# A change to a kernel

A Trainium2 kernel in raw Bass. Each change is traced through the code before it is run; then its result is given, and at the end why.

## The inputs

From the reference program:

~~~python
kernel_name = 'mk_cond_resid_d2_seqx_r4_0b37c4'
~~~

The reference program's inputs, by name, type and shape:

~~~text
x: float32 [8, 256, 256]
cond_1024: float32 [8, 256]
L0_cond_weight: float32 [256, 256]
L1_cond_Wxz: float32 [256, 256]
L1_cond_bxz: float32 [256]
L1_cond_Whz: float32 [256, 256]
L1_cond_bhz: float32 [256]
L1_cond_Wxr: float32 [256, 256]
L1_cond_bxr: float32 [256]
L1_cond_Whr: float32 [256, 256]
L1_cond_bhr: float32 [256]
L1_cond_Wxh: float32 [256, 256]
L1_cond_bxh: float32 [256]
L1_cond_Whh: float32 [256, 256]
L1_cond_bhh: float32 [256]
L1_cond_Whq: float32 [256, 256]
L1_cond_bhq: float32 [256]
~~~

## The kernel

This version passes the check below.

~~~python
import concourse.bass as bass
from concourse import mybir
from contextlib import ExitStack
def modulated_linear_then_gru(
    nc: bass.Bass,
    x_cm: bass.AP,
    cond_cm: bass.AP,
    w_mod_cm: bass.AP,
    w_in_cm: bass.AP,
    w_rec_cm: bass.AP,
    w_out_cm: bass.AP,
    gate_bias: bass.AP,
    out_bias: bass.AP,
    out: bass.AP,
):
    fp32 = mybir.dt.float32
    bf16 = mybir.dt.bfloat16
    ALU = mybir.AluOpType
    ACT = mybir.ActivationFunctionType
    P = 128
    KC = x_cm.shape[1]
    C = P * KC
    B = cond_cm.shape[2]
    T = x_cm.shape[2] // B
    BLOCK = 16
    BC = BLOCK * B
    BODY = 2 * BLOCK
    ITERS = T // BODY
    NB = T // BLOCK
    GROUPS = 4
    GC = T * B // GROUPS
    PARTS = 3
    R, Z, G = 0, 1, 2
    EPS = 1e-8
    SCALE = float(C) ** -0.5
    ctx = ExitStack()
    with ctx:
        def sb(name, shape, dt=fp32):
            return ctx.enter_context(nc.sbuf_tensor(name, shape, dt))
        def pb(name):
            return ctx.enter_context(nc.psum_tensor(name, [P, 512], fp32))
        def sem(name):
            return ctx.enter_context(nc.semaphore(name))
        x = sb("x", [P, KC, T * B])
        x1 = sb("x1", [P, KC, (1 + NB + 1) * BC])
        cond = sb("cond", [P, KC, B])
        w_mod = sb("w_mod", [P, KC, C])
        w_in = sb("w_in", [P, 3, KC, C])
        w_rec = sb("w_rec", [P, 3, KC, C])
        w_rest = sb("w_rest", [P, 3, KC, C])
        w_part = [sb(f"w_part{i}", [P, 3, KC, C], bf16) for i in range(PARTS)]
        w_out = sb("w_out", [P, KC, C])
        bq = sb("bq", [P, KC])
        bias = sb("bias", [96, 3, C])
        bias_hi = sb("bias_hi", [96, 3, C], bf16)
        bias_rest = sb("bias_rest", [96, 3, C])
        bias_mid = sb("bias_mid", [96, 3, C], bf16)
        bias_rest2 = sb("bias_rest2", [96, 3, C])
        bias_parts = sb("bias_parts", [96, 3, C], bf16)
        ones = sb("ones", [96, BC], bf16)
        ys = sb("ys", [P, KC, B])
        ys_sq = sb("ys_sq", [P, KC, B])
        w_mod_sq = sb("w_mod_sq", [P, KC, C])
        d_sq = sb("d_sq", [P, KC, B])
        minus_half = sb("minus_half", [P, KC, B])
        d = sb("d", [P, KC, B])
        xs = sb("xs", [P, KC, T, B])
        lin = sb("lin", [P, KC, T, B])
        PART = 3 * B
        hidden = sb("hidden", [P, KC, BODY, PARTS * PART])
        r_hidden = sb("r_hidden", [P, KC, PARTS, B])
        r_gate = sb("r_gate", [P, KC, B])
        z_sum = sb("z_sum", [P, KC, B])
        z_pre = sb("z_pre", [P, KC, B])
        scan_mul = sb("scan_mul", [P, KC, PART])
        result = sb("result", [P, 2, KC, BC])
        hidden_bf = hidden[:, :, :, :].bitcast(bf16)
        r_hidden_bf = r_hidden[:, :, :, :].rearrange("p k g b -> p k (g b)").bitcast(bf16)
        every_chunk = slice(0, KC)
        def h_word(k, slot, part=0):
            return hidden[:, k, slot, PART * part + 2:PART * (part + 1):3]
        def h_parts(k, slot, lo, hi):
            return hidden_bf[:, k, slot, 2 * PART * lo + 5:2 * PART * hi:6]
        def rh_parts(k, lo, hi):
            return r_hidden_bf[:, k, 2 * B * lo + 1:2 * B * hi:2]
        chunk_bank = [[pb(f"chunk_bank{p}{k}") for k in range(KC)] for p in range(2)]
        z_bank = [pb(f"z_bank{p}") for p in range(2)]
        z_rec_bank = pb("z_rec_bank")
        y_bank = pb("y_bank")
        lin_bank = [chunk_bank[1], [z_bank[1], y_bank]]
        def pre(parity, gate, m, lo, hi):
            if gate == Z:
                return z_bank[parity][:, m * BC + lo * B:m * BC + hi * B]
            at = 0 if gate == R else BC
            return chunk_bank[parity][m][:, at + lo * B:at + hi * B]
        ld_cond, ld_wmod, ld_bias, ld_bq = sem("ld_cond"), sem("ld_wmod"), sem("ld_bias"), sem("ld_bq")
        ld_x = [sem(f"ld_x{i}") for i in range(GROUPS)]
        ld_win, ld_wrec, ld_wout = sem("ld_win"), sem("ld_wrec"), sem("ld_wout")
        dve_step = sem("dve_step")
        ys_ready = sem("ys_ready")
        wsq_ready = sem("wsq_ready")
        dsq_ready = sem("dsq_ready")
        d_sq_ready = sem("d_sq_ready")
        exponent_ready = sem("exponent_ready")
        d_ready = sem("d_ready")
        bias_ready = sem("bias_ready")
        part_ready = sem("part_ready")
        rest_ready = sem("rest_ready")
        xs_ready = sem("xs_ready")
        linp_ready = sem("linp_ready")
        lin_ready = sem("lin_ready")
        x1_ready = sem("x1_ready")
        y_ready = sem("y_ready")
        res_ready = sem("res_ready")
        stored = [sem(f"stored{q}") for q in range(2)]
        pre_r = [sem(f"pre_r{k}") for k in range(KC)]
        rec_z = sem("rec_z")
        pre_g = [sem(f"pre_g{k}") for k in range(KC)]
        r_ready = [sem(f"r_ready{k}") for k in range(KC)]
        g_ready = [sem(f"g_ready{k}") for k in range(KC)]
        rh_ready = [sem(f"rh_ready{k}") for k in range(KC)]
        rh_rest = sem("rh_rest")
        rh_rest2 = sem("rh_rest2")
        z_summed = sem("z_summed")
        pre_z = sem("pre_z")
        h_ready = [sem(f"h_ready{k}") for k in range(KC)]
        h_rest = [sem(f"h_rest{k}") for k in range(KC)]
        h_rest2 = sem("h_rest2")
        block = ctx.enter_context(nc.Block())
        @block.sync
        def _(sp):
            sp.dma_start(cond[:, :, :], cond_cm).then_inc(ld_cond, 16)
            for q in range(2):
                sp.sem_inc(stored[q], 16)
            sp.dma_start(x[:, :, 0:GC], x_cm[:, :, 0:GC]).then_inc(ld_x[0], 16)
            sp.dma_start(w_rec[:, :, :, :], w_rec_cm).then_inc(ld_wrec, 16)
            for i in range(1, GROUPS):
                at = slice(i * GC, (i + 1) * GC)
                sp.dma_start(x[:, :, at], x_cm[:, :, at]).then_inc(ld_x[i], 16)
            sp.dma_start(w_out[:, :, :], w_out_cm).then_inc(ld_wout, 16)
            def store(n, parity):
                sp.wait_ge(res_ready, (n + 1) * KC)
                sp.dma_start(out[:, :, bass.ds(n * BC, BC)], result[:, 1 - parity, :, :]
                             ).then_inc(stored[1 - parity], 16)
            with sp.Fori(0, ITERS) as it:
                for p in range(2):
                    store(it * 2 + p, p)
            store(NB, 0)
            sp.wait_ge(stored[0], 16 + 16 * ITERS)
            sp.wait_ge(stored[1], 16 + 16 * (ITERS + 1))
        @block.gpsimd
        def _(pool):
            nc.gpsimd.memset(minus_half[:, :, :], -0.5).then_inc(exponent_ready, 1)
            nc.gpsimd.memset(x1[:, :, 0:BC], 0.0)
            nc.gpsimd.memset(x1[:, :, (1 + NB) * BC:], 0.0).then_inc(x1_ready, 1)
            pool.wait_ge(exponent_ready, 1)
            pool.wait_ge(d_sq_ready, 1)
            nc.gpsimd.tensor_tensor(d[:, :, :], d_sq[:, :, :], minus_half[:, :, :], ALU.pow).then_inc(d_ready, 1)
            for i in range(GROUPS):
                pool.wait_ge(lin_ready, i + 1)
                for k in range(KC):
                    add = nc.gpsimd.tensor_tensor(
                        x1[:, k, BC + i * GC:BC + (i + 1) * GC],
                        lin[:, k, :, :].rearrange("p t b -> p (t b)")[:, i * GC:(i + 1) * GC],
                        x[:, k, i * GC:(i + 1) * GC], ALU.add)
                add.then_inc(x1_ready, 1)
        @block.scalar
        def _(act):
            act.dma_start(w_mod[:, :, :], w_mod_cm).then_inc(ld_wmod, 16)
            act.dma_start(bias[:, :, :], gate_bias).then_inc(ld_bias, 16)
            act.dma_start(w_in[:, :, :, :], w_in_cm).then_inc(ld_win, 16)
            act.dma_start(bq[:, :], out_bias).then_inc(ld_bq, 16)
            act.wait_ge(ld_wrec, 16)
            nc.scalar.activation(w_part[0][:, :, :, :], w_rec[:, :, :, :], ACT.Copy).then_inc(part_ready, 1)
            act.wait_ge(rest_ready, 1)
            nc.scalar.activation(w_part[1][:, :, :, :], w_rest[:, :, :, :], ACT.Copy).then_inc(part_ready, 1)
            with act.Fori(0, ITERS) as it:
                for s in range(BODY):
                    t = it * BODY + s
                    p, j = s // BLOCK, s % BLOCK
                    for k in range(KC):
                        act.wait_ge(pre_r[k], t + 1)
                        nc.scalar.activation(r_gate[:, k, :], pre(p, R, k, j, j + 1),
                                             ACT.Sigmoid).then_inc(r_ready[k], 1)
                    act.wait_ge(pre_z, t + 1)
                    nc.scalar.activation(scan_mul[:, :, 2::3], z_pre[:, :, :], ACT.Sigmoid, scale=-1.0)
                    for k in range(KC):
                        act.wait_ge(pre_g[k], t + 1)
                        nc.scalar.activation(hidden[:, k, (s - 1) % BODY, 3:3 + PART:3], pre(p, G, k, j, j + 1),
                                             ACT.Tanh).then_inc(g_ready[k], 1)
        @block.vector
        def _(dve):
            done = [0]
            def own(ins):
                done[0] += 1
                ins.then_inc(dve_step, 1)
                dve.wait_ge(dve_step, done[0])
            def split_h(slot, t1):
                for k in range(KC):
                    dve.wait_ge(h_ready[k], t1)
                    nc.vector.tensor_tensor(h_word(k, slot, 1), h_word(k, slot), h_parts(k, slot, 0, 1), ALU.subtract
                                            ).then_inc(h_rest[k], 1)
                dve.wait_ge(h_rest[1], t1)
                nc.vector.tensor_tensor(h_word(every_chunk, slot, 2), h_word(every_chunk, slot, 1),
                                        h_parts(every_chunk, slot, 1, 2), ALU.subtract).then_inc(h_rest2, 1)
                nc.vector.tensor_copy(hidden[:, :, slot, 4:4 + PART:3], h_word(every_chunk, slot))
            dve.wait_ge(ld_cond, 16)
            own(nc.vector.tensor_scalar(ys[:, :, :], cond[:, :, :], SCALE, None, ALU.mult))
            nc.vector.tensor_tensor(ys_sq[:, :, :], ys[:, :, :], ys[:, :, :], ALU.mult).then_inc(ys_ready, 1)
            dve.wait_ge(ld_wmod, 16)
            nc.vector.tensor_tensor(w_mod_sq[:, :, :], w_mod[:, :, :], w_mod[:, :, :], ALU.mult).then_inc(wsq_ready, 1)
            def scale_x(i):
                dve.wait_ge(ld_x[i], 16)
                steps = slice(i * T // GROUPS, (i + 1) * T // GROUPS)
                for k in range(KC):
                    mul = nc.vector.tensor_tensor(
                        xs[:, k, steps, :], x[:, k, i * GC:(i + 1) * GC].rearrange("p (t b) -> p t b", b=B),
                        ys[:, k, :].unsqueeze(1).to_broadcast([P, T // GROUPS, B]), ALU.mult)
                mul.then_inc(xs_ready, 1)
            def modulate(i):
                dve.wait_ge(linp_ready, i + 1)
                steps = slice(i * T // GROUPS, (i + 1) * T // GROUPS)
                for k in range(KC):
                    mul = nc.vector.tensor_tensor(
                        lin[:, k, steps, :], lin_bank[i % 2][k][:, :].rearrange("p (t b) -> p t b", b=B),
                        d[:, k, :].unsqueeze(1).to_broadcast([P, T // GROUPS, B]), ALU.mult)
                mul.then_inc(lin_ready, 1)
            scale_x(0)
            own(nc.vector.memset(hidden[:, :, :, :], 0.0))
            for k in range(KC):
                nc.vector.tensor_copy(h_word(k, BODY - 1), cond[:, k, :]).then_inc(h_ready[k], 1)
            dve.wait_ge(dsq_ready, 1)
            nc.vector.tensor_scalar(d_sq[:, :, :], z_rec_bank[:, 0:KC * B].rearrange("p (k b) -> p k b", k=KC),
                                    EPS, None, ALU.add).then_inc(d_sq_ready, 1)
            split_h(BODY - 1, 1)
            own(nc.vector.memset(scan_mul[:, :, :], 0.0))
            own(nc.vector.memset(scan_mul[:, :, 1::3], -1.0))
            own(nc.vector.memset(ones[:, :], 1.0))
            for i in range(1, GROUPS):
                scale_x(i)
                if i == 1:
                    dve.wait_ge(d_ready, 1)
                modulate(i - 1)
                if i == 1:
                    dve.wait_ge(ld_bias, 16)
                    own(nc.vector.tensor_copy(bias_hi[:, :, :], bias[:, :, :]))
                    own(nc.vector.tensor_tensor(bias_rest[:, :, :], bias[:, :, :], bias_hi[:, :, :], ALU.subtract))
                    own(nc.vector.tensor_copy(bias_mid[:, :, :], bias_rest[:, :, :]))
                    own(nc.vector.tensor_tensor(bias_rest2[:, :, :], bias_rest[:, :, :], bias_mid[:, :, :],
                                                ALU.subtract))
                    nc.vector.tensor_copy(bias_parts[0:32, :, :], bias_hi[0:32, :, :])
                    nc.vector.tensor_copy(bias_parts[32:64, :, :], bias_mid[32:64, :, :])
                    nc.vector.tensor_copy(bias_parts[64:96, :, :], bias_rest2[64:96, :, :]).then_inc(bias_ready, 1)
                if i == 2:
                    dve.wait_ge(part_ready, 1)
                    nc.vector.tensor_tensor(w_rest[:, :, :, :], w_rec[:, :, :, :], w_part[0][:, :, :, :],
                                            ALU.subtract).then_inc(rest_ready, 1)
            modulate(GROUPS - 1)
            dve.wait_ge(part_ready, 2)
            nc.vector.tensor_tensor(w_part[2][:, :, :, :], w_rest[:, :, :, :], w_part[1][:, :, :, :],
                                    ALU.subtract).then_inc(rest_ready, 1)
            dve.wait_ge(ld_bq, 16)
            def finish(it, n, parity, k):
                if k == 0:
                    dve.wait_ge(stored[1 - parity], it * 16 + 16)
                nc.vector.scalar_tensor_tensor(
                    out=result[:, 1 - parity, k, :], in0=y_bank[:, k * BC:(k + 1) * BC], scalar=bq[:, k:k + 1],
                    in1=x1[:, k, bass.ds(n * BC, BC)], op0=ALU.add, op1=ALU.add).then_inc(res_ready, 1)
            with dve.Fori(0, ITERS) as it:
                for s in range(BODY):
                    t = it * BODY + s
                    p, j = s // BLOCK, s % BLOCK
                    n = it * 2 + p
                    before = (s - 1) % BODY
                    for k in range(KC):
                        dve.wait_ge(r_ready[k], t + 1)
                        nc.vector.tensor_tensor(r_hidden[:, k, 0, :], r_gate[:, k, :], h_word(k, before),
                                                ALU.mult).then_inc(rh_ready[k], 1)
                    dve.wait_ge(rh_ready[1], t + 1)
                    nc.vector.tensor_tensor(r_hidden[:, :, 1, :], r_hidden[:, :, 0, :],
                                            r_hidden_bf[:, :, 1:2 * B:2], ALU.subtract).then_inc(rh_rest, 1)
                    dve.wait_ge(rec_z, t + 1)
                    nc.vector.tensor_reduce(
                        z_sum[:, :, :],
                        z_rec_bank[:, 0:KC * PARTS * B].rearrange("p (m g b) -> p m b g", m=KC, g=PARTS),
                        axis=mybir.AxisListType.X, op=ALU.add).then_inc(z_summed, 1)
                    dve.wait_ge(rh_rest, t + 1)
                    nc.vector.tensor_tensor(r_hidden[:, :, 2, :], r_hidden[:, :, 1, :],
                                            r_hidden_bf[:, :, 2 * B + 1:4 * B:2], ALU.subtract).then_inc(rh_rest2, 1)
                    dve.wait_ge(z_summed, t + 1)
                    nc.vector.tensor_tensor(
                        z_pre[:, :, :], z_sum[:, :, :],
                        z_bank[p][:, 0:KC * BC].rearrange("p (m c) -> p m c", m=KC)[:, :, j * B:(j + 1) * B],
                        ALU.add).then_inc(pre_z, 1)
                    if j in (8, 9):
                        if j == 8:
                            dve.wait_ge(y_ready, n + 1)
                        finish(it, n, p, j - 8)
                    for k in range(KC):
                        dve.wait_ge(g_ready[k], t + 1)
                        nc.vector.tensor_tensor_scan(hidden[:, k, s, 0:PART], scan_mul[:, k, :],
                                                     hidden[:, k, before, 2:2 + PART], 0.0, ALU.mult, ALU.add
                                                     ).then_inc(h_ready[k], 1)
                    split_h(s, t + 2)
            dve.wait_ge(y_ready, NB + 1)
            for k in range(KC):
                finish(ITERS, NB, 0, k)
        @block.tensor
        def _(pe):
            def product(cols, w, m, moving, first):
                for k in range(KC):
                    mm = nc.tensor.matmul(cols, w[:, k, m * P:(m + 1) * P], moving(k),
                                          start=(first and k == 0), stop=True, skip_group_check=True)
                return mm
            def in_tile(n, parity, gate, m, k):
                first = k == 0 and (gate == R or (gate == Z and m == 0))
                return nc.tensor.matmul(pre(parity, gate, m, 0, BLOCK), w_in[:, gate, k, m * P:(m + 1) * P],
                                        x1[:, k, bass.ds((n + 1) * BC, BC)],
                                        start=first, stop=True, skip_group_check=True)
            def in_bias(parity, gate, m):
                return nc.tensor.matmul(pre(parity, gate, m, 0, BLOCK), bias_parts[:, gate, m * P:(m + 1) * P],
                                        ones[:, :], start=False, stop=True, skip_group_check=True)
            def out_tile(parity, m, k):
                return nc.tensor.matmul(y_bank[:, m * BC:(m + 1) * BC], w_out[:, k, m * P:(m + 1) * P],
                                        h_word(k, slice(parity * BLOCK, (parity + 1) * BLOCK)),
                                        start=(m == 0 and k == 0), stop=True, skip_group_check=True)
            def rec(cols, gate, m, k, wp, moving, first=False):
                return nc.tensor.matmul(cols, w_part[wp][:, gate, k, m * P:(m + 1) * P], moving,
                                        start=first, stop=True, skip_group_check=True)
            pe.wait_ge(ys_ready, 1)
            pe.wait_ge(wsq_ready, 1)
            for m in range(KC):
                mm = product(z_rec_bank[:, m * B:(m + 1) * B], w_mod_sq, m, lambda k: ys_sq[:, k, :], m == 0)
            mm.then_inc(dsq_ready, 1)
            pe.wait_ge(ld_wmod, 16)
            for i in range(GROUPS):
                pe.wait_ge(xs_ready, i + 1)
                if i >= 2:
                    pe.wait_ge(lin_ready, i - 1)
                for m in range(KC):
                    mm = product(lin_bank[i % 2][m][:, :], w_mod, m,
                                 lambda k: xs[:, k, i * T // GROUPS:(i + 1) * T // GROUPS, :]
                                 .rearrange("p t b -> p (t b)"), True)
                mm.then_inc(linp_ready, 1)
                if i == 1:
                    pe.wait_ge(ld_win, 16)
                    pe.wait_ge(bias_ready, 1)
                    pe.wait_ge(x1_ready, 2)
                    for gate in (R, Z, G):
                        for m in range(KC):
                            for k in range(KC):
                                in_tile(0, 0, gate, m, k)
                            in_bias(0, gate, m)
            pe.wait_ge(lin_ready, GROUPS)
            pe.wait_ge(x1_ready, 1 + GROUPS)
            pe.wait_ge(part_ready, 2)
            pe.wait_ge(rest_ready, 2)
            pe.wait_ge(ld_wout, 16)
            OUT_AT = {1: (0, 0), 2: (0, 1), 3: (1, 0), 4: (1, 1)}
            IN_AT = {j: c for j, c in zip((0, 5, 6, 7, 8, 9, 10, 11, 12, 13, 14, 15),
                                          [(g, m, k) for g in (R, Z, G) for m in range(KC) for k in range(KC)])}
            FIRST_PART = ((0, 0), (1, 0), (0, 1), (1, 1))
            with pe.Fori(0, ITERS) as it:
                for s in range(BODY):
                    t = it * BODY + s
                    p, j = s // BLOCK, s % BLOCK
                    n = it * 2 + p
                    before = (s - 1) % BODY
                    for k, m in FIRST_PART:
                        if m == 0:
                            pe.wait_ge(h_ready[k], t + 1)
                        for wp in range(PARTS):
                            rec(pre(p, R, m, j, j + 1), R, m, k, wp, h_parts(k, before, 0, 1))
                    for k in range(KC):
                        pe.wait_ge(h_rest[k], t + 1)
                        for m in range(KC):
                            for wp in range(2):
                                rec(pre(p, R, m, j, j + 1), R, m, k, wp, h_parts(k, before, 1, 2))
                    pe.wait_ge(h_rest2, t + 1)
                    for m in range(KC):
                        for k in range(KC):
                            mm = rec(pre(p, R, m, j, j + 1), R, m, k, 0, h_parts(k, before, 2, 3))
                        mm.then_inc(pre_r[m], 1)
                    for m in range(KC):
                        for k in range(KC):
                            for wp in range(3):
                                mm = rec(z_rec_bank[:, m * PARTS * B:(m + 1) * PARTS * B], Z, m, k, wp,
                                         h_parts(k, before, 0, PARTS), m == 0 and k == 0 and wp == 0)
                    mm.then_inc(rec_z, 1)
                    for k, m in FIRST_PART:
                        if m == 0:
                            pe.wait_ge(rh_ready[k], t + 1)
                        for wp in range(PARTS):
                            rec(pre(p, G, m, j, j + 1), G, m, k, wp, rh_parts(k, 0, 1))
                    pe.wait_ge(rh_rest, t + 1)
                    for m in range(KC):
                        for k in range(KC):
                            for wp in range(2):
                                rec(pre(p, G, m, j, j + 1), G, m, k, wp, rh_parts(k, 1, 2))
                    pe.wait_ge(rh_rest2, t + 1)
                    for m in range(KC):
                        for k in range(KC):
                            mm = rec(pre(p, G, m, j, j + 1), G, m, k, 0, rh_parts(k, 2, 3))
                        mm.then_inc(pre_g[m], 1)
                    if j in OUT_AT:
                        m, k = OUT_AT[j]
                        if m == 0 and k == 0 and p == 1:
                            pe.wait_ge(res_ready, n * KC)
                        mm = out_tile(1 - p, m, k)
                        if m == KC - 1 and k == KC - 1:
                            mm.then_inc(y_ready, 1)
                    if j in IN_AT:
                        gate, m, k = IN_AT[j]
                        in_tile(n + 1, 1 - p, gate, m, k)
                        if k == KC - 1:
                            in_bias(1 - p, gate, m)
            for k in range(KC):
                pe.wait_ge(h_ready[k], T + 1)
            pe.wait_ge(res_ready, KC * NB)
            for m in range(KC):
                for k in range(KC):
                    mm = out_tile(1, m, k)
            mm.then_inc(y_ready, 1)
def kernel(**inputs):
    import numpy as np
    import concourse.bacc as bacc
    from concourse.bass_utils import run_bass_kernel_spmd
    def channel_major(a):
        return np.ascontiguousarray(np.asarray(a).T.reshape(-1, 128, a.shape[0]).transpose(1, 0, 2))
    x = np.asarray(inputs["x"])
    nb, nt, nch = x.shape
    w = {g: (inputs[f"L1_cond_Wx{g}"], inputs[f"L1_cond_Wh{g}"]) for g in "rzh"}
    bias = np.zeros((96, 3, nch), x.dtype)
    for i, g in enumerate("rzh"):
        for row in (0, 32, 64):
            bias[row, i] = inputs[f"L1_cond_bx{g}"]
            bias[row + 1, i] = inputs[f"L1_cond_bh{g}"]
    arrays = {
        "x_cm": channel_major(x.transpose(1, 0, 2).reshape(nt * nb, nch)),
        "cond_cm": channel_major(inputs["cond_1024"]),
        "w_mod_cm": channel_major(np.asarray(inputs["L0_cond_weight"]).T),
        "w_in_cm": np.ascontiguousarray(np.stack([channel_major(w[g][0]) for g in "rzh"], 1)),
        "w_rec_cm": np.ascontiguousarray(np.stack([channel_major(w[g][1]) for g in "rzh"], 1)),
        "w_out_cm": channel_major(inputs["L1_cond_Whq"]),
        "gate_bias": bias,
        "out_bias": np.ascontiguousarray(np.asarray(inputs["L1_cond_bhq"]).reshape(-1, 128).T),
    }
    nc = bacc.Bacc("TRN2", target_bir_lowering=False, num_devices=1)
    args = [nc.dram_tensor(k, a.shape, mybir.dt.from_np(a.dtype), kind="ExternalInput").ap() for k, a in arrays.items()]
    out = nc.dram_tensor("out_cm", (128, nch // 128, (nt + 16) * nb), mybir.dt.from_np(x.dtype), kind="ExternalOutput").ap()
    modulated_linear_then_gru(nc, *args, out)
    got = run_bass_kernel_spmd(nc, [arrays], core_ids=[0]).results[0]["out_cm"]
    return np.ascontiguousarray(got[:, :, 16 * nb:].reshape(128, nch // 128, nt, nb).transpose(3, 2, 1, 0).reshape(nb, nt, nch))
~~~

## The check

Each version is built for the chip and then run in the instruction-level simulator with its race detector on. The run must end, and the outputs must be finite and agree with the reference within bounds. A version can fail by a data race, a semaphore race, a deadlock, NaN or inf, wrong values, a read of memory that it has not written, or a refusal by the build. The simulator fills memory that was never written with NaN and refuses most reads of bytes that still belong to an earlier tile.

## Change 1, to the kernel above

~~~diff
--- before.py
+++ after.py
@@ -369,17 +369,18 @@
                     for k, m in FIRST_PART:
                         if m == 0:
                             pe.wait_ge(h_ready[k], t + 1)
-                        for wp in range(PARTS):
-                            rec(pre(p, R, m, j, j + 1), R, m, k, wp, h_parts(k, before, 0, 1))
+                        if 1:
+                            rec(pre(p, R, m, j, j + 1), R, m, k, 2, h_parts(k, before, 0, 1))
                     for k in range(KC):
                         pe.wait_ge(h_rest[k], t + 1)
                         for m in range(KC):
-                            for wp in range(2):
-                                rec(pre(p, R, m, j, j + 1), R, m, k, wp, h_parts(k, before, 1, 2))
+                            for g in range(2):
+                                rec(pre(p, R, m, j, j + 1), R, m, k, 1, h_parts(k, before, g, g + 1))
                     pe.wait_ge(h_rest2, t + 1)
                     for m in range(KC):
                         for k in range(KC):
-                            mm = rec(pre(p, R, m, j, j + 1), R, m, k, 0, h_parts(k, before, 2, 3))
+                            for g in range(3):
+                                mm = rec(pre(p, R, m, j, j + 1), R, m, k, 0, h_parts(k, before, g, g + 1))
                         mm.then_inc(pre_r[m], 1)
                     for m in range(KC):
                         for k in range(KC):
@@ -390,17 +391,18 @@
                     for k, m in FIRST_PART:
                         if m == 0:
                             pe.wait_ge(rh_ready[k], t + 1)
-                        for wp in range(PARTS):
-                            rec(pre(p, G, m, j, j + 1), G, m, k, wp, rh_parts(k, 0, 1))
+                        if 1:
+                            rec(pre(p, G, m, j, j + 1), G, m, k, 2, rh_parts(k, 0, 1))
                     pe.wait_ge(rh_rest, t + 1)
                     for m in range(KC):
                         for k in range(KC):
-                            for wp in range(2):
-                                rec(pre(p, G, m, j, j + 1), G, m, k, wp, rh_parts(k, 1, 2))
+                            for g in range(2):
+                                rec(pre(p, G, m, j, j + 1), G, m, k, 1, rh_parts(k, g, g + 1))
                     pe.wait_ge(rh_rest2, t + 1)
                     for m in range(KC):
                         for k in range(KC):
-                            mm = rec(pre(p, G, m, j, j + 1), G, m, k, 0, rh_parts(k, 2, 3))
+                            for g in range(3):
+                                mm = rec(pre(p, G, m, j, j + 1), G, m, k, 0, rh_parts(k, g, g + 1))
                         mm.then_inc(pre_g[m], 1)
                     if j in OUT_AT:
                         m, k = OUT_AT[j]
~~~

### Trace

1. Diff by hunk.
 - R, first group: `for wp in range(PARTS)` becomes one `rec` with `w_part[2]` on h part 0, after `h_ready[k]`.
 - R, middle group: weight parts 0,1 on h part 1 become `w_part[1]` on h parts 0,1, after `h_rest[k]`.
 - R, last group: `w_part[0]` on part 2 becomes `w_part[0]` on parts 0,1,2, after `h_rest2`; `pre_r[m]` follows.
 - G: the same three edits with `rh_parts`, `rh_ready`, `rh_rest`, `rh_rest2`, `pre_g[m]`.
 - Banks touched: `chunk_bank[p][m]`. No semaphore, shape or allocation changes.

2. Is the set of products the same? Old pairs (weight part, state part) for each (m,k): (0,0),(1,0),(2,0),(0,1),(1,1),(0,2). New pairs: (2,0),(1,0),(1,1),(0,0),(0,1),(0,2). These are the same six, each once. The first group covers four (k,m) pairs through `FIRST_PART`; the middle and last groups loop over both m and both k. Each m therefore still gets 12 matmuls for R and 12 for G. Nothing is dropped or doubled.

3. Do accumulation flags still hold? `rec(..., first=False)` gives `start=False` for all changed calls. The columns were opened by `in_tile`, whose `first` is true only for gate R with k == 0 among the chunk banks. The PSUM page of the Trainium skill says a matmul without the first flag adds where the written bit is set. R columns and G columns had their bits set by the input tiles of block n: for block 0 by the prologue, later by `IN_AT`, at j=0 and j=5 to 15 of the previous block. Reordering adds within a bank clears no bit. The clear for the other parity at j=0 targets `chunk_bank[1-p][0]`, a different bank.

4. Could the new R reads of part 0 precede their producer? At t=0, before = 31. Part 0 of k is the high half of `h_word(k, 31)`, written by the `tensor_copy` incrementing `h_ready[k]` to 1, and the first group waits for 1. The middle group reads part 0 again after `h_rest[k] >= 1`, and part 1, written by the subtract with that very increment. For k=0 the queue already passed both `h_ready` waits. The last group reads parts 0,1 of both k; `h_rest[0]` and `h_rest[1]` were waited, and part 2 has `h_rest2 >= 1`. At t=17 the numbers are 18 in each wait, with before = 16, written by the scan of t=16 as increment 18. At t=T-1, `h_ready` is T, the increment of scan T-2. Every producer is covered.

5. Part 0 is now read later: can something overwrite it? Other writers to slot `before` during step t are the Tanh output at words `3:3+PART:3`, residue 0 mod 3, and the copy at words `4:4+PART:3`, residue 1. Part 0 uses words 2,5,...,3B-1, residue 2. The last Tanh word is 3B and the last copy word 3B+1, while part 1 starts at 3B+2. No bytes meet. The scan of step t writes slot s, another slot, and returns to `before` only 31 steps on, behind `h_ready` waits fed through `g_ready` and `pre_g` of later steps. Those increments sit on matmuls issued after these reads, and the TensorE page states that matmuls start and finish in program order.

6. Same question for `r_hidden`, which has one copy, not a ring. Part 0 of k=0 is rewritten at step t+1 after `r_ready[0] >= t+2`. That needs `pre_r[0] >= t+2`, whose increment rides on an R matmul of step t+1, behind all G matmuls of step t, including the m=1 group issued after `pre_g[0]`. So the fact that `pre_g[0]` fires while m=1 still reads parts 0 to 2 exposes nothing: `pre_g` releases only Tanh and the scan, and neither writes `r_hidden`. Part 1 is rewritten after `rh_ready[1] >= t+2`, and part 2 after `rh_rest`, both later than the same chain.

7. New G reads against producers: the first group waits `rh_ready[0]`, then `rh_ready[1]`, before any m=1 product. The middle group waits `rh_rest >= t+1`, which follows the single subtract for both k; it reads parts 0 and 1. The last waits `rh_rest2`. The reads of part 0 while the vector queue writes part 1 or part 2 touch other words, since `rh_parts(k,lo,hi)` starts at bf16 index 2*B*lo+1 and ends before 2*B*hi.

8. PSUM collisions: Sigmoid reads `chunk_bank[p][0]` after `pre_r[0]`. TensorE then writes bank [p][1], which Sigmoid for k=1 reads only after `pre_r[1]`, and `z_rec_bank`. G returns to bank [p][0] after `rh_ready[0]`, itself after `r_ready[0]`. Order (0,0),(1,0),(0,1),(1,1) reaches bank [p][1] after `rh_ready[1]`. Tanh reads of bank [p][0] end before `h_ready[0] = t+2`, needed by the next R write there; bank [p][1] waits behind `h_ready[1]`. The longer last group for m=1 stays inside bank [p][1], so bank separation holds.

9. Operands and names: each moving view is [P, B] bf16 at stride 6 or 2 elements, a form already used; weights `w_part[1]`, `w_part[2]` are guarded by `part_ready 2` and `rest_ready 2`. The new `g` hides no outer name used later; `G` is distinct, and the generator's `g` has its own scope. `mm` is bound by the last g=2 trip with k=1, so the increment covers the last product. Semaphore totals remain one per m per step.

10. Values: small terms are now added before large ones, in fp32. Only rounding order differs, of the order of fp32 rounding, which a recurrence with gates does not amplify more than before.

11. Weighing: no fault surfaced. The riskiest access is the late read of `r_hidden` part 0 by the m=1 group after `pre_g[0]`; it closes through `dve.wait_ge(r_ready[k], t + 1)` of the following step, fed by `mm.then_inc(pre_r[m], 1)` behind it in TensorE order. The forecast is a clean run.

Verdict before the run: it passes the check (chance of passing: 95 in 100).

### Result

The version passed the check.

## Why change 1 passed

A near version failed with a data race:

~~~text
PsumBankConflict: PSUM bank conflict (core 0): PE WRITE(chunk_bank01) and the earlier Activation READ(chunk_bank01) both use PSUM bank 1, partitions 0-31, and nothing orders them: the earlier instruction is Activation instruction #8 and engine PE is only synchronized with Activation instructions through #7.
Prior Instruction I-136 : ACT Activation wait:S[pre_r1]>=R[Activation_tmp_131] out=[dt.float32@r_gate_set+8:[[16, 128], [1, 8]]] in=[dt.float32@chunk_bank01_set:[[512, 128], [1, 8]], 0, 1, 0] func=ActivationFunctionType.Sigmoid  update:S[r_ready1]++1
[cut]
~~~

From that version to this one:

~~~diff
--- before.py
+++ after.py
@@ -367,7 +367,8 @@
                     n = it * 2 + p
                     before = (s - 1) % BODY
-                    for k in range(KC):
-                        pe.wait_ge(h_ready[k], t + 1)
-                        for m in range(KC):
+                    for k, m in FIRST_PART:
+                        if m == 0:
+                            pe.wait_ge(h_ready[k], t + 1)
+                        if 1:
                             rec(pre(p, R, m, j, j + 1), R, m, k, 2, h_parts(k, before, 0, 1))
                     for k in range(KC):
@@ -388,7 +389,8 @@
                                          h_parts(k, before, 0, PARTS), m == 0 and k == 0 and wp == 0)
                     mm.then_inc(rec_z, 1)
-                    for k in range(KC):
-                        pe.wait_ge(rh_ready[k], t + 1)
-                        for m in range(KC):
+                    for k, m in FIRST_PART:
+                        if m == 0:
+                            pe.wait_ge(rh_ready[k], t + 1)
+                        if 1:
                             rec(pre(p, G, m, j, j + 1), G, m, k, 2, rh_parts(k, 0, 1))
                     pe.wait_ge(rh_rest, t + 1)
~~~

The place most easily broken is the first write to the second bank of a parity, `chunk_bank[p][1]`, in the group that multiplies `w_part[2]`. A Sigmoid or Tanh for k=1 may still be reading that bank when the k=0 half is ready.

`FIRST_PART = ((0, 0), (1, 0), (0, 1), (1, 1))` holds (k, m) pairs, and the wait stands under `if m == 0:`. TensorE thus passes the waits for k=0 and k=1 before any m=1 product. In the G group, `rh_ready[1]` follows `r_ready[1]`, so the Sigmoid that reads `chunk_bank[p][1]` has completed.

The near version looped k outside m. After `rh_ready[0]` alone it issued (k=0, m=1). Its message names a PE WRITE of `chunk_bank01` against the Sigmoid READ of I-136, Activation instruction #8, with PE synchronized only through #7. On the scalar queue, four DMA starts and two Copy activations make #7 and #8 the first step's two Sigmoids, if DMAs are counted (likely).

The R hunk is the twin: (k=0, m=1) after `h_ready[0]` could meet the Tanh for k=1 (not run as a separate failure). Change 1 keeps the order and only moves products into later groups, each still in bank m. The six part pairs per (m, k) are unchanged. The PSUM page asks for guarding by bank and quadrant, so disjoint columns would not help.

On a chip. No chip run of this version is shown, and a pass in the simulator leaves that open.

The trace in hindsight. Step 8 decided it: it named the `FIRST_PART` order and tied `chunk_bank[p][1]` to `rh_ready[1]` and `h_ready[1]`. Step 11 ranked the late `r_hidden` read as riskiest, yet the near version's failure lay in the bank order.

Step 5 is false in its list: "Other writers to slot `before` during step t are the Tanh output ... and the copy". The two subtracts of `split_h` can also still be writing that slot, at words from 3B+2 and from 6B+2. Part 0 ends at 3B-1, so the conclusion stands.

Step 10 says "small terms are now added before large ones", which holds only between the weight parts: in the last group `w_part[0]` meets part 0 before the smaller parts 1 and 2, and the input and bias products are in the bank already. The rest of step 10 was a guess about rounding; the pass settles it within the check's bounds.

To carry over. When matmuls into several PSUM banks are regrouped or reordered, check for each bank's first write after a read by another engine that a wait already passed covers that reader, not merely the reader of the neighbouring bank.
